# A change to a kernel

A Trainium2 kernel in Tile. Each change is traced through the code before it is run; then its result is given, and at the end why.

## The inputs

From the reference program:

~~~python
kernel_name = 'mk_conv_attn_hybrid_d4_conv_nhwc128_9c205d'
~~~

The reference program's inputs, by name, type and shape:

~~~text
x: float32 [8, 56, 56, 128]
L0_conv_w_in: float32 [128, 128]
L0_conv_b_in: float32 [128]
L0_conv_dw_w: float32 [128, 1, 3, 3]
L0_conv_dw_b: float32 [128]
L0_conv_bn_g: float32 [128]
L0_conv_bn_b: float32 [128]
L0_conv_bn_m: float32 [128]
L0_conv_bn_v: float32 [128]
L0_conv_w_off: float32 [128, 72]
L0_conv_b_off: float32 [72]
L0_conv_w_msk: float32 [128, 36]
L0_conv_b_msk: float32 [36]
L0_conv_w_out: float32 [128, 128]
L0_conv_b_out: float32 [128]
L0_conv_ln1_g: float32 [128]
L0_conv_ln1_b: float32 [128]
L0_conv_w_fc1: float32 [128, 512]
L0_conv_b_fc1: float32 [512]
L0_conv_w_fc2: float32 [512, 128]
L0_conv_b_fc2: float32 [128]
L0_conv_ln2_g: float32 [128]
L0_conv_ln2_b: float32 [128]
L0_conv_gamma1: float32 [128]
L0_conv_gamma2: float32 [128]
L2_attn_W_k: float32 [128, 128]
L2_attn_W_q: float32 [128, 128]
L2_attn_W_v: float32 [128, 128]
L2_attn_W_o: float32 [128, 128]
L2_ffn_gate_w: float32 [64, 128]
L2_ffn_gate_b: float32 [64]
L2_ffn_weight1: float32 [64, 129, 512]
L2_ffn_weight2: float32 [64, 513, 128]
L3_attn_w_in: float32 [384, 128]
L3_attn_w_out: float32 [128, 128]
L3_attn_b_out: float32 [128]
L3_attn_ln_w: float32 [128]
L3_ffn_gate_w: float32 [64, 128]
L3_ffn_gate_b: float32 [64]
L3_ffn_weight1: float32 [64, 129, 512]
L3_ffn_weight2: float32 [64, 513, 128]
~~~

## The kernel

This version passes the check below. Parts that the changes do not touch are left out, as marked.

~~~python
from contextlib import ExitStack
import concourse.bass as bass
import concourse.tile as tile
from concourse import mybir
from concourse._compat import with_exitstack
from concourse.masks import make_identity
F32 = mybir.dt.float32
I32 = mybir.dt.int32
AF = mybir.ActivationFunctionType
ALU = mybir.AluOpType
AX = mybir.AxisListType
PSUM = bass.MemoryType.PSUM
DRAM = bass.MemoryType.DRAM
NB, IH, IW, C = 8, 56, 56, 128
S = IH * IW
T = 112
NT = S // T
GT = 4
NG = NT // GT
QC = GT * T
KT = -(-S // 128)
PW = IW + 2
GRP, NP, CG = 4, 9, 32
GP = GRP * NP
# ... lines 25 to 28 left out
PH, PX, NX = 7, 4, 14
SW = PX + 4
KP = (PH + 4) * SW
R4 = 4 * C
WB, WCOLS, WSTEP, WITER, WEPS = 64, NB * S * C // 64, 9, 5, 0.01
WHALF = WCOLS // 2
HD, DK = 8, 16
H3, D3 = 4, 32
# ... lines 37 to 42 stand in the diff
    nc = tc.nc
    k = Consts()
    k.ident = pool.tile([128, 128], F32, name="ident")
    make_identity(nc, k.ident)
    k.eps = pool.tile([128, 1], F32, name="eps_col")
    nc.vector.memset(k.eps, EPS)
    k.mhalf = pool.tile([128, 32], F32, name="mhalf")
# ... lines 50 to 55 stand in the diff
    nc.sync.dma_start(t, ap.partition_broadcast(parts))
    return t
def col(nc, pool, ap, name):
    n = ap.shape[0] // 128
    t = pool.tile([128, n], F32, name=name)
    with nc.allow_non_contiguous_dma(reason="a small vector over the partitions"):
        nc.sync.dma_start(t, ap.rearrange("(n p) -> p n", p=128))
    return t
def norm_stats(nc, k, pool, x, n, tag):
    st = pool.tile([T, n, 6], F32, tag=tag + "st", name=tag + "st")
    mv = pool.tile([T, n, 2], F32, tag=tag + "mv", name=tag + "mv")
    rs = pool.tile([T, n], F32, tag=tag + "rs", name=tag + "rs")
    for i in range(n):
        nc.vector.bn_stats(st[:, i], x[:, i])
        nc.vector.bn_aggr(mv[:, i], st[:, i])
    nc.scalar.activation(rs, mv[:, :, 1], AF.Sqrt, bias=k.eps[:T])
    nc.vector.reciprocal(rs, rs)
    return mv, rs
def normalize(nc, out, x, mv, rs, i):
# ... lines 75 to 82 left out
def conv_layer(tc, k, x, w, z):
    nc = tc.nc
    n_batch = x.shape[0]
    with ExitStack() as ctx:
        cp = ctx.enter_context(tc.tile_pool(name="l0c", bufs=1))
        dp = ctx.enter_context(tc.tile_pool(name="l0d", bufs=1, space=DRAM))
# ... lines 89 to 94 left out
        q.w_in = cp.tile([C, C], F32, name="w_in")
# ... lines 96 to 98 left out
        q.w_out = cp.tile([C, C], F32, name="w_out")
        nc.sync.dma_start(q.w_out, w["w_out"])
        q.w1 = cp.tile([C, R4], F32, name="w1")
        nc.sync.dma_start(q.w1, w["w_fc1"])
        q.w2 = cp.tile([C, 4, C], F32, name="w2")
        nc.sync.dma_start(q.w2, w["w_fc2"].rearrange("(f p) c -> p f c", p=128))
        q.b1 = col(nc, cp, w["b_fc1"], "b1")
        q.b_out = col(nc, cp, w["b_out"], "b_out")
        q.b2 = col(nc, cp, w["b_fc2"], "b2")
# ... lines 108 to 118 left out
        with ExitStack() as pre:
            ip = pre.enter_context(tc.tile_pool(name="l0i", bufs=1))
# ... lines 121 to 200 left out
                acc = hp.tile([C, IH, IW], F32, name="acc")
# ... lines 202 to 209 left out
                hT = hp.tile([C, PH, PX, T // NX, NX], F32, name="hT")
# ... lines 211 to 268 left out
def advance(gens, n=1):
    for g in list(gens[:n]):
        try:
            next(g)
        except StopIteration:
            gens.remove(g)
def sample_near(tc, k, q, n_batch):
    nc = tc.nc
    with ExitStack() as ctx:
        bp = ctx.enter_context(tc.tile_pool(name="snb", bufs=1))
        op = ctx.enter_context(tc.tile_pool(name="sno", bufs=1))
        xp = ctx.enter_context(tc.tile_pool(name="snx", bufs=3))
        hp = ctx.enter_context(tc.tile_pool(name="snh", bufs=1))
        rp = ctx.enter_context(tc.tile_pool(name="snr", bufs=2))
        wp = ctx.enter_context(tc.tile_pool(name="snw", bufs=2))
        ps = ctx.enter_context(tc.tile_pool(name="sns", bufs=4, space=PSUM))
        pst = ctx.enter_context(tc.tile_pool(name="snt", bufs=2, space=PSUM))
        psp = ctx.enter_context(tc.tile_pool(name="snp", bufs=2, space=PSUM))
        WS = KP * GRP + SW * GRP - (PX - 1) * GRP
# ... lines 288 to 323 left out
                    pr = rp.tile([T, 2 * PX, 3, 3 * GRP], F32, name="pr")[:, : n_r * PX]
# ... lines 325 to 379 left out
        def drain(gens):
            while gens:
                advance(gens, len(gens))
        flight = []
# ... lines 384 to 404 left out
        drain(flight)
def token_norm(nc, k, wp, x, out):
    st = wp.tile([T, GT, 6], F32, name="st")
    mv = wp.tile([T, GT, 2], F32, name="mv")
    rs = wp.tile([T, GT], F32, name="rs")
    ms = wp.tile([T, GT], F32, name="ms")
# ... lines 411 to 458 left out
    nc.scalar.activation(mT, p, AF.Identity, bias=q.b2)
# ... lines 460 to 470 left out
        bp = ctx.enter_context(tc.tile_pool(name="sab", bufs=1))
        wp = ctx.enter_context(tc.tile_pool(name="saw", bufs=1))
        ps = ctx.enter_context(tc.tile_pool(name="sap", bufs=6, space=PSUM))
        idx = bp.tile([T, NT, GP], I32, name="idx")
        wt = bp.tile([T, NT, GP, 4], F32, name="wt4")
        with tc.tile_pool(name="sac", bufs=1) as tp:
            corner_table(tc, k, q, x, n, tp, ps)
        with tc.tile_pool(name="saa", bufs=1) as tp:
# ... lines 479 to 578 left out
    part = bp.tile([T, 1], I32, name="part")
    nc.gpsimd.iota(part, pattern=[[0, 1]], base=0, channel_multiplier=1)
    pf = bp.tile([T, 1], F32, name="pf")
    nc.vector.tensor_copy(pf, part)
    py = bp.tile([T, 1], F32, name="py")
# ... lines 584 to 612 left out
    at = bp.tile([T, 2, NT, GP], F32, name="at")
# ... lines 614 to 637 left out
    row = bp.tile([T, NT, GP], F32, name="row")
# ... lines 639 to 656 left out
    first = (0, -WHALF % WSTEP)
# ... lines 658 to 662 left out
        bp = ctx.enter_context(tc.tile_pool(name="l1b", bufs=1))
        wp = ctx.enter_context(tc.tile_pool(name="l1w", bufs=3))
        sp = ctx.enter_context(tc.tile_pool(name="l1s", bufs=2))
        ps = ctx.enter_context(tc.tile_pool(name="l1p", bufs=3, space=PSUM))
        ps1 = ctx.enter_context(tc.tile_pool(name="l1p1", bufs=1, space=PSUM))
        ps2 = ctx.enter_context(tc.tile_pool(name="l1p2", bufs=2, space=PSUM))
# ... lines 669 to 677 left out
        tot = bp.tile([2 * WB, 1], F32, name="tot")
# ... lines 679 to 717 left out
        mean = bp.tile([2 * WB, 1], F32, name="mean")
# ... lines 719 to 723 left out
        sq = bp.tile([WB, WB], F32, name="sq")
# ... lines 725 to 727 left out
        ones = bp.tile([WB, WB], F32, name="ones")
        nc.vector.memset(ones, 1.0)
        p = ps.tile([WB, 1], F32, tag="m", name="p_norm")
        nc.tensor.matmul(p, ones, ssum, start=True, stop=True)
# ... lines 732 to 758 left out
        both = bp.tile([2 * WB, 2 * WB], F32, name="both")
# ... lines 760 to 783 left out
def load_tokens(nc, dst, src):
    nc.sync.dma_start(dst, src.rearrange("(t p) c -> p t c", p=T))
def norm_and_transpose(nc, k, pool, ps, tag, x, xn, xT):
    mv, rs = norm_stats(nc, k, pool, x, NT, "nt")
# ... lines 788 to 803 left out
    n_b = yv.shape[1]
    with ExitStack() as ctx:
        cp = ctx.enter_context(tc.tile_pool(name="akc", bufs=1))
        bp = ctx.enter_context(tc.tile_pool(name="akb", bufs=2))
        ps = ctx.enter_context(tc.tile_pool(name="akp", bufs=6, space=PSUM))
# ... lines 809 to 821 left out
            mv = bp.tile([T, NT, 2], F32, name="mv")
            st = bp.tile([T, NT, 6], F32, name="st")
# ... lines 824 to 827 left out
            xT = bp.tile([C, S], F32, name="xT")
            for g in range(NG):
                xn = bp.tile([T, GT, C], F32, name="xn")
# ... lines 831 to 868 left out
            sq = bp.tile([128, 2 * KT * 4, DK], F32, name="sq", bufs=1)
            v = va.rearrange("p g t j d -> p (g t j) d")[:, :, :DK]
            nc.gpsimd.tensor_tensor(sq, v, v, ALU.mult)
            top = bp.tile([128, 2 * KT * 4], F32, name="top")
# ... lines 873 to 878 left out
        one = cp.tile([1, 1], F32, name="top_1")
        nc.vector.tensor_reduce(one, p, AX.X, ALU.max)
        p = ps.tile([128, 1], F32, tag="m", name="p_low")
        nc.tensor.matmul(p, k.ones, one, start=True, stop=True)
# ... lines 883 to 887 left out
    rs = pool.tile([T, n], F32, name="rs")
# ... lines 889 to 893 left out
    n_b = yv.shape[1]
    with ExitStack() as ctx:
        kp = ctx.enter_context(tc.tile_pool(name="atk", bufs=2))
        bp = ctx.enter_context(tc.tile_pool(name="atb", bufs=1))
        wp = ctx.enter_context(tc.tile_pool(name="atw", bufs=2))
        ep = ctx.enter_context(tc.tile_pool(name="ate", bufs=5))
# ... lines 900 to 902 left out
        parts = [(n, g) for n in range(n_b) for g in range(2)]
# ... lines 904 to 906 left out
        xn = bp.tile([T, NT, C], F32, name="xn")
        pr = bp.tile([E, S], F32, name="pr")
        sel = bp.tile([E, S], F32, name="sel")
        pooled = bp.tile([C, E], F32, name="pooled")
# ... lines 911 to 961 left out
            st = wp.tile([T, GT, 6], F32, name="st")
            mv = wp.tile([T, GT, 2], F32, name="mv")
# ... lines 964 to 971 left out
            xT = wp.tile([C, QC], F32, name="xT")
# ... lines 973 to 982 left out
        def choose(n):
            select_tokens(nc, wp, pr, sel)
            nc.sync.dma_start(sel_out[n], sel)
            yield
            yield
            yield
            for c in range(NG):
                p = psm.tile([T, GT, E], F32, tag="m", name="p_sel")
                for i in range(GT):
                    t = c * GT + i
                    nc.tensor.transpose(
                        p[:, i], sel[:, t * T : (t + 1) * T], k.ident[:E, :E]
                    )
                sT = wp.tile([T, GT, E], F32, name="sT")
                nc.vector.tensor_copy(sT, p)
                yield
                p = psm.tile([C, E], F32, tag="m", name="p_pool")
                for i in range(GT):
                    nc.tensor.matmul(
                        p, xn[:, c * GT + i], sT[:, i], start=(i == 0), stop=(i == GT - 1)
                    )
                if c == 0:
                    nc.vector.tensor_copy(pooled, p)
                else:
                    nc.vector.tensor_tensor(pooled, pooled, p, ALU.add)
                yield
            nc.sync.dma_start(pool_out[n], pooled)
# ... lines 1010 to 1045 left out
    n_b = yv.shape[1]
    with tc.For_i(0, n_b) as n:
        with tc.tile_pool(name="tok1", bufs=1) as tp:
# ... lines 1049 to 1091 left out
        bp = ctx.enter_context(tc.tile_pool(name="anb", bufs=1))
        wp = ctx.enter_context(tc.tile_pool(name="anw", bufs=3))
# ... lines 1094 to 1100 left out
        qT = bp.tile([128, S], F32, name="qT")
        nc.vector.tensor_scalar(qT, kT, w.one16, None, ALU.subtract)
        part = bp.tile([T, NT, 4, 4], F32, name="part")
        top = bp.tile([T, NT, 4, 32], F32, name="top")
# ... lines 1105 to 1169 left out
    top = wp.tile([E, 1], F32, name="top")
    nc.vector.tensor_reduce(top, pr, AX.X, ALU.max, negate=True)
    tot = wp.tile([E, 1], F32, name="tot")
    nc.scalar.activation(pr, pr, AF.Exp, bias=top, accum_out=tot)
    nc.vector.reciprocal(tot, tot)
    nc.vector.tensor_scalar(pr, pr, tot, None, ALU.mult)
    best = wp.tile([E, 8], F32, name="best")
    nc.vector.max(best, pr)
    nc.vector.match_replace(out=sel, in_to_replace=best, in_values=pr, imm_value=-1.0)
    nc.vector.scalar_tensor_tensor(sel, sel, 0.0, pr, ALU.is_lt, ALU.mult)
def route(tc, k, t_sb, gate_w, gate_b, pool_out, sel_out):
    nc = tc.nc
    with ExitStack() as ctx:
        bp = ctx.enter_context(tc.tile_pool(name="rtb", bufs=1))
        wp = ctx.enter_context(tc.tile_pool(name="rtw", bufs=2))
        ps = ctx.enter_context(tc.tile_pool(name="rtp", bufs=4, space=PSUM))
        ps1 = ctx.enter_context(tc.tile_pool(name="rtp1", bufs=1, space=PSUM))
        xn = bp.tile([T, NT, C], F32, name="xn")
        xT = bp.tile([C, S], F32, name="xT")
        norm_and_transpose(nc, k, wp, ps, "m", t_sb, xn, xT)
        pr = bp.tile([E, S], F32, name="pr")
        for c in range(NG):
            cols = slice(c * QC, (c + 1) * QC)
            p = ps.tile([E, QC], F32, tag="m", name="p_g")
            nc.tensor.matmul(p, gate_w, xT[:, cols], start=True, stop=True)
            nc.vector.tensor_scalar(pr[:, cols], p, gate_b, None, ALU.add)
        sel = bp.tile([E, S], F32, name="sel")
        select_tokens(nc, wp, pr, sel)
        nc.sync.dma_start(sel_out, sel)
        acc = ps1.tile([C, E], F32, name="acc")
        for g in range(NG):
            p = ps.tile([T, GT, E], F32, tag="m", name="p_sel")
            for i in range(GT):
                t = g * GT + i
                nc.tensor.transpose(
                    p[:, i], sel[:, t * T : (t + 1) * T], k.ident[:E, :E]
                )
            sT = wp.tile([T, GT, E], F32, name="sT")
            nc.scalar.copy(sT, p)
            for i in range(GT):
                t = g * GT + i
                nc.tensor.matmul(
                    acc, xn[:, t], sT[:, i], start=(t == 0), stop=(t == NT - 1)
                )
# ... lines 1214 to 1268 stand in the diff
        bp = ctx.enter_context(tc.tile_pool(name="spb", bufs=1))
        ps = ctx.enter_context(tc.tile_pool(name="spp", bufs=3, space=PSUM))
        sel = bp.tile([E, S], F32, name="sel")
        nc.sync.dma_start(sel, sel_in)
        oe = bp.tile([E, C], F32, name="oe")
        nc.scalar.dma_start(oe, out_in)
        for g in range(NG):
            p = ps.tile([T, GT, C], F32, tag="m", name="p_s")
            for i in range(GT):
                t = g * GT + i
                nc.tensor.matmul(
                    p[:, i], sel[:, t * T : (t + 1) * T], oe, start=True, stop=True
                )
            tiles = slice(g * GT, (g + 1) * GT)
            nc.vector.tensor_tensor(t_sb[:, tiles], t_sb[:, tiles], p, ALU.add)
def linear_context(tc, k, w, t_sb, xT_out, ctx_out, max_out):
    nc = tc.nc
    with ExitStack() as ctx:
        bp = ctx.enter_context(tc.tile_pool(name="lcb", bufs=1))
        wp = ctx.enter_context(tc.tile_pool(name="lcw", bufs=3))
        ps = ctx.enter_context(tc.tile_pool(name="lcp", bufs=4, space=PSUM))
        ps1 = ctx.enter_context(tc.tile_pool(name="lcp1", bufs=1, space=PSUM))
        xn = bp.tile([T, NT, C], F32, name="xn")
        xT = bp.tile([C, S], F32, name="xT")
        norm_and_transpose(nc, k, wp, ps, "m", t_sb, xn, xT)
        nc.sync.dma_start(xT_out, xT)
        part = bp.tile([C, NG], F32, name="part")
# ... lines 1296 to 1324 left out
def context_weights(tc, k, w, pool, ctx_in, max_in):
    nc = tc.nc
    n_b = ctx_in.shape[0]
    cw = pool.tile([C, C], F32, name="cw")
    with ExitStack() as ctx:
        bp = ctx.enter_context(tc.tile_pool(name="cwb", bufs=1))
        ps = ctx.enter_context(tc.tile_pool(name="cwp", bufs=1, space=PSUM))
        parts = bp.tile([C, n_b, C + 1], F32, name="parts")
        nc.sync.dma_start(parts, ctx_in.rearrange("n c e -> c n e"))
        tops = bp.tile([C, n_b], F32, name="tops")
        with nc.allow_non_contiguous_dma(reason="a few maxima of each channel"):
            nc.sync.dma_start(tops, max_in.rearrange("n c o -> c (n o)"))
        top = bp.tile([C, 1], F32, name="top")
        nc.vector.tensor_reduce(top, tops, AX.X, ALU.max, negate=True)
        nc.scalar.activation(tops, tops, AF.Exp, bias=top)
        tot = bp.tile([C, C + 1], F32, name="tot")
        nc.vector.memset(tot, 0.0)
        for b in range(n_b):
            nc.vector.scalar_tensor_tensor(
                tot, parts[:, b], tops[:, b : b + 1], tot, ALU.mult, ALU.add
            )
        den = bp.tile([C, 1], F32, name="den")
        nc.vector.reciprocal(den, tot[:, C : C + 1])
        blk = bp.tile([C, C], F32, name="blk")
        nc.vector.memset(blk, 0.0)
        for h in range(H3):
            r = slice(h * D3, (h + 1) * D3)
            nc.vector.tensor_scalar(
                blk[r, r], tot[r, r], den[r], 1.0 / (n_b * S), ALU.mult, ALU.mult
            )
        p = ps.tile([C, C], F32, name="p_blk")
        nc.tensor.transpose(p, blk, k.ident)
        blkT = bp.tile([C, C], F32, name="blkT")
        nc.vector.tensor_copy(blkT, p)
        p = ps.tile([C, C], F32, name="p_cw")
        nc.tensor.matmul(p, blkT, w.w_out, start=True, stop=True)
        nc.vector.tensor_copy(cw, p)
    return cw
def linear_attention(tc, k, w, cw, t_sb, xT_in):
    nc = tc.nc
    G = GT * H3
    with ExitStack() as ctx:
# ... lines 1367 to 1372 left out
        for g in range(NG):
# ... lines 1374 to 1391 left out
            qT = wp.tile([C, QC], F32, name="qT")
            transpose_group(nc, k, ps, "m", qT, q, nc.scalar.copy)
            p = ps.tile([T, GT, C], F32, tag="m", name="p_y")
            for i in range(GT):
                nc.tensor.matmul(
                    p[:, i], qT[:, i * T : (i + 1) * T], cw, start=True, stop=True
                )
            nc.vector.tensor_tensor(
                y[:, g * GT : (g + 1) * GT],
                p,
                w.b_out.unsqueeze(1).to_broadcast([T, GT, C]),
                ALU.add,
            )
        mv, rs = norm_stats(nc, k, bp, y, NT, "la")
        for t in range(NT):
            normalize(nc, y[:, t], y[:, t], mv, rs, t)
        nc.vector.tensor_tensor(
# ... lines 1409 to 1414 stand in the diff
    raw = pool.tile([128, m, 128], F32, name=name + "_raw")
    nc.sync.dma_start(raw, ap.rearrange("(m p) c -> p m c", p=128))
    for i in range(m):
        p = ps.tile([128, 128], F32, tag="tr", name="p_tr")
        nc.tensor.transpose(p, raw[:, i], k.ident)
        nc.vector.tensor_copy(t[:, i * 128 : (i + 1) * 128], p)
    return t
def gate_weights(nc, k, pool, ps, gate_w, gate_b, name):
    raw = pool.tile([E, C], F32, name=name + "_raw")
    nc.sync.dma_start(raw, gate_w)
    p = ps.tile([C, E], F32, tag="tr", name="p_tr")
# ... lines 1426 to 1434 stand in the diff
    n_b = out.shape[0]
    with ExitStack() as ctx:
        cp = ctx.enter_context(tc.tile_pool(name="tlc", bufs=1))
        dp = ctx.enter_context(tc.tile_pool(name="tld", bufs=1, space=DRAM))
        t_a = dp.tile([n_b, S, C], F32, name="t_a")
        t_b = dp.tile([n_b, S, C], F32, name="t_b")
        t_c = dp.tile([n_b, S, C], F32, name="t_c")
        kT_d = dp.tile([n_b, 2, 128, S], F32, name="kT_d")
        va_d = dp.tile([n_b, 2, 128, KT * 128], F32, name="va_d")
        xT_d = dp.tile([n_b, C, S], F32, name="xT_d")
        ctx_d = dp.tile([n_b, C, C + 1], F32, name="ctx_d")
        max_d = dp.tile([n_b, C, 1], F32, name="max_d")
        sel_d = [dp.tile([n_b, E, S], F32, name=f"sel_d{i}") for i in range(2)]
        pool_d = [dp.tile([n_b, C, E], F32, name=f"pool_d{i}") for i in range(2)]
        oe_d = [dp.tile([n_b, E, C], F32, name=f"oe_d{i}") for i in range(2)]
        w = Consts()
        with tc.tile_pool(name="tlp", bufs=2, space=PSUM) as ps:
            wkT = transposed(nc, k, cp, ps, a["L2_attn_W_k"], "wkT")
            w.wk = cp.tile([C, HD, 32], F32, name="wk")
# ... lines 1454 to 1456 left out
            )
            w.wv = wkT
            w.wo = transposed(nc, k, cp, ps, a["L2_attn_W_o"], "wo")
            w.w_in = transposed(nc, k, cp, ps, a["L3_attn_w_in"], "w_in")
            w.w_out = transposed(nc, k, cp, ps, a["L3_attn_w_out"], "w_out")
            gates = [
                gate_weights(
                    nc, k, cp, ps, a[f"L{i}_ffn_gate_w"], a[f"L{i}_ffn_gate_b"], f"gate{i}"
# ... lines 1465 to 1507 stand in the diff
    dp = ctx.enter_context(tc.tile_pool(name="between", bufs=1, space=DRAM))
    n_b = a["x"].shape[0]
    k = make_consts(tc, cp)
    z = dp.tile([IH, n_b, IW, C], F32, name="z")
    y = dp.tile([IH, n_b, IW, C], F32, name="y")
    w = {n.removeprefix("L0_conv_"): v for n, v in a.items() if n.startswith("L0_")}
    conv_layer(tc, k, a["x"], w, z)
    whiten_layer(tc, k, z, y)
    token_layers(tc, k, a, y, out.rearrange("n h w c -> n (h w) c"))
_L0 = [
    "w_in", "b_in", "dw_w", "dw_b", "bn_g", "bn_b", "bn_m", "bn_v", "w_off", "b_off",
    "w_msk", "b_msk", "w_out", "b_out", "ln1_g", "ln1_b", "w_fc1", "b_fc1", "w_fc2",
    "b_fc2", "ln2_g", "ln2_b", "gamma1", "gamma2",
]
_FFN = ["gate_w", "gate_b", "weight1", "weight2"]
# ... lines 1523 to 1530 left out
_OUT = ((NB, IH, IW, C), "float32")
# ... lines 1532 to 1551 left out
~~~

## The check

Each version is built for the chip and then run in the instruction-level simulator with its race detector on. The run must end, and the outputs must be finite and agree with the reference within bounds. A version can fail by a data race, a semaphore race, a deadlock, NaN or inf, wrong values, a read of memory that it has not written, or a refusal by the build. The simulator fills memory that was never written with NaN and refuses most reads of bytes that still belong to an earlier tile. Tile gives a tile its slot at its first write; tiles of one tag take their slots in the order in which the code first writes them, while other ready work may be reordered; a deadlock over slots is found when the kernel is built. The race detector takes semaphore waits and drains, with what follows from them, as order. Queue order serves between TensorE's matmuls and transposes, except in the row-tile case below; on another engine it does not order a compute instruction's write after an earlier compute instruction's read, whatever the distance. It also counts as data races, when nothing orders them, two engines on one PSUM bank and 32-partition quadrant, reads included; two matmuls from different row tiles of one tiling mode into one bank and quadrant; and two Pool instructions in which different Q7 cores both read or both write the same 16 partitions, the cores being counted from each operand's start partition. A wait on an engine's compute instruction covers its earlier compute instructions. Most reads of SBUF or PSUM bytes last written under another tensor's name are refused, padding included.

## Change 1, to the kernel above

~~~diff
--- before.py
+++ after.py
@@ -37,6 +37,8 @@
 E, HID, EG = 64, 512, 4
 EPS = 1e-5
 SMALL = 60.0
+BOUND = 40.0
+TG, NTT = 4, NB * S // 128
 class Consts:
     pass
 def make_consts(tc, pool):
@@ -50,6 +52,11 @@
     nc.vector.memset(k.mhalf, -0.5)
     k.ones = pool.tile([1, 128], F32, name="ones_row")
     nc.vector.memset(k.ones, 1.0)
+    k.ones_c = pool.tile([128, 1], F32, name="ones_col")
+    nc.vector.memset(k.ones_c, 1.0)
+    k.rows4 = pool.tile([EG, EG, 32], F32, name="rows4")
+    nc.vector.tensor_copy(k.rows4, k.ident[:EG, :EG].unsqueeze(2).to_broadcast([EG, EG, 32]))
+    k.rows4 = k.rows4.rearrange("p a b -> p (a b)")
     return k
 def row_bc(nc, pool, ap, parts, name):
     t = pool.tile([parts, ap.shape[-1]], F32, name=name)
@@ -1214,55 +1221,6 @@
         out = wp.tile([C, E], F32, name="pooled")
         nc.vector.tensor_copy(out, acc)
         nc.sync.dma_start(pool_out, out)
-def experts(tc, k, pooled, weight1, weight2, out):
-    nc = tc.nc
-    n_b = pooled.shape[0]
-    with ExitStack() as ctx:
-        cp = ctx.enter_context(tc.tile_pool(name="exc", bufs=1))
-        wp = ctx.enter_context(tc.tile_pool(name="exw", bufs=3))
-        ps = ctx.enter_context(tc.tile_pool(name="exp", bufs=2, space=PSUM))
-        x = cp.tile([C, n_b, E], F32, name="x")
-        nc.sync.dma_start(x, pooled.rearrange("n c e -> c n e"))
-        for e0 in range(0, E, EG):
-            es = slice(e0, e0 + EG)
-            w1 = wp.tile([C, EG, HID], F32, name="w1")
-            nc.sync.dma_start(w1, weight1[es, :C, :].rearrange("e d h -> d e h"))
-            b1 = wp.tile([1, EG, HID], F32, name="b1")
-            nc.scalar.dma_start(b1, weight1[es, C : C + 1, :].rearrange("e d h -> d e h"))
-            w2 = wp.tile([128, EG, 4, C], F32, name="w2")
-            for i in range(EG):
-                nc.sync.dma_start(
-                    w2[:, i],
-                    weight2[e0 + i, :HID, :].rearrange("(f p) o -> p f o", p=128),
-                )
-            b2 = wp.tile([1, EG, C], F32, name="b2")
-            nc.scalar.dma_start(
-                b2, weight2[es, HID : HID + 1, :].rearrange("e d o -> d e o")
-            )
-            p = ps.tile([128, EG, 4, n_b], F32, tag="h", name="p_h")
-            for i in range(EG):
-                for f in range(4):
-                    cols = slice(f * 128, (f + 1) * 128)
-                    nc.tensor.matmul(
-                        p[:, i, f], w1[:, i, cols], x[:, :, e0 + i], start=True, stop=False
-                    )
-                    nc.tensor.matmul(
-                        p[:, i, f], b1[:, i, cols], k.ones[:, :n_b], start=False, stop=True
-                    )
-            h = wp.tile([128, EG, 4, n_b], F32, name="h")
-            nc.scalar.activation(h, p, AF.Gelu)
-            p = ps.tile([n_b, EG, C], F32, tag="o", name="p_o")
-            for i in range(EG):
-                for f in range(4):
-                    nc.tensor.matmul(
-                        p[:, i], h[:, i, f], w2[:, i, f], start=(f == 0), stop=False
-                    )
-                nc.tensor.matmul(
-                    p[:, i], k.ones[:, :n_b], b2[:, i], start=False, stop=True
-                )
-            o = wp.tile([n_b, EG, C], F32, name="o")
-            nc.vector.tensor_copy(o, p)
-            nc.sync.dma_start(out[:, es, :], o)
 def spread(tc, t_sb, sel_in, out_in):
     nc = tc.nc
     with ExitStack() as ctx:
@@ -1409,6 +1367,419 @@
             y, y, w.ln_w.unsqueeze(1).to_broadcast([T, NT, C]), ALU.mult
         )
         nc.vector.tensor_tensor(t_sb, t_sb, y, ALU.add)
+def pieces(lo, n):
+    out = []
+    while n:
+        b, at = divmod(lo, S)
+        m = min(n, S - at)
+        out.append((b, at, m))
+        lo, n = lo + m, n - m
+    return out
+def staggered(gens):
+    flight = []
+    for g in gens:
+        flight.append(g)
+        advance(flight, len(flight))
+    while flight:
+        advance(flight, len(flight))
+def flat_tiles(ap):
+    return ap.rearrange("n s c -> (n s) c").rearrange("(i p) c -> p i c", p=128)
+def expert_layer(tc, k, wp, x, weight1, weight2, out, between=None):
+    nc = tc.nc
+    n_b = out.shape[0]
+    with ExitStack() as ctx:
+        cp = ctx.enter_context(tc.tile_pool(name="elc", bufs=1))
+        hp = ctx.enter_context(tc.tile_pool(name="elh", bufs=2))
+        ps = ctx.enter_context(tc.tile_pool(name="elp", bufs=2, space=PSUM))
+        o_all = cp.tile([128, E // EG, C], F32, name="o_all")
+        def group(g):
+            e0 = g * EG
+            es = slice(e0, e0 + EG)
+            w1 = wp.tile([C, EG, HID], F32, name="w1")
+            nc.sync.dma_start(w1, weight1[es, :C, :].rearrange("e d h -> d e h"))
+            b1 = hp.tile([EG, HID], F32, name="b1")
+            nc.scalar.dma_start(b1, weight1[es, C, :])
+            w2 = wp.tile([128, EG, 4, C], F32, name="w2")
+            for i in range(EG):
+                nc.sync.dma_start(
+                    w2[:, i],
+                    weight2[e0 + i, :HID, :].rearrange("(f p) o -> p f o", p=128),
+                )
+            b2 = hp.tile([EG, C], F32, name="b2")
+            nc.scalar.dma_start(b2, weight2[es, HID, :])
+            if between is not None:
+                between(g)
+            yield
+            p = ps.tile([128, HID], F32, tag="h", name="p_h")
+            for i in range(EG):
+                r = slice(32 * i, 32 * i + 32)
+                nc.tensor.matmul(p[r], x[:, e0 + i], w1[:, i], start=True, stop=False)
+            for i in range(EG):
+                r = slice(32 * i, 32 * i + 32)
+                nc.tensor.matmul(p[r], k.rows4[:, r], b1, start=False, stop=True)
+            h = hp.tile([128, HID], F32, name="h")
+            nc.scalar.activation(h, p, AF.Gelu)
+            yield
+            p = ps.tile([128, 4, 128], F32, tag="t", name="p_ht")
+            for f in range(4):
+                nc.tensor.transpose(p[:, f], h[:, f * 128 : (f + 1) * 128], k.ident)
+            hT = hp.tile([128, 4, 128], F32, name="hT")
+            nc.vector.tensor_copy(hT, p)
+            yield
+            p = ps.tile([128, C], F32, tag="o", name="p_o")
+            for f in range(4):
+                for i in range(EG):
+                    r = slice(32 * i, 32 * i + 32)
+                    nc.tensor.matmul(
+                        p[r], hT[:, f, r], w2[:, i, f], start=(f == 0), stop=False
+                    )
+            for i in range(EG):
+                r = slice(32 * i, 32 * i + 32)
+                nc.tensor.matmul(p[r], k.rows4[:, r], b2, start=False, stop=True)
+            nc.vector.tensor_copy(o_all[:, g], p)
+        staggered(group(g) for g in range(E // EG))
+        ov = out.rearrange("n (g i) c -> i n g c", i=EG)
+        for i in range(EG):
+            nc.scalar.dma_start(ov[i], o_all[32 * i : 32 * i + n_b])
+def load_experts(nc, pool, oe_in):
+    oe = pool.tile([2 * E, NB // 2, C], F32, name="oe")
+    for h in range(2):
+        nc.scalar.dma_start(
+            oe[E * h : E * h + E],
+            oe_in.rearrange("(m h) e c -> h e m c", h=2)[h],
+        )
+    return oe
+def spread_group(nc, pool, p, g, sel_in, oe):
+    at = 0
+    sel = pool.tile([2 * E, TG * 128], F32, name="sel")
+    parts = []
+    for b, a, m in pieces(g * TG * 128, TG * 128):
+        rows = slice(E * (b % 2), E * (b % 2) + E)
+        nc.sync.dma_start(sel[rows, at : at + m], sel_in[b, :, a : a + m])
+        while m:
+            n = min(m, 128 - at % 128)
+            parts.append((at, n, rows, b // 2))
+            at, m = at + n, m - n
+    yield
+    for at, n, rows, m in parts:
+        nc.tensor.matmul(
+            p[at % 128 : at % 128 + n, at // 128],
+            sel[rows, at : at + n],
+            oe[rows, m],
+            start=True,
+            stop=True,
+        )
+def group_stats(nc, k, wp, t, tag):
+    st = wp.tile([128, TG, 6], F32, tag=tag + "st", name=tag + "st")
+    mv = wp.tile([128, TG, 2], F32, tag=tag + "mv", name=tag + "mv")
+    rs = wp.tile([128, TG], F32, tag=tag + "rs", name=tag + "rs")
+    ms = wp.tile([128, TG], F32, tag=tag + "ms", name=tag + "ms")
+    for i in range(TG):
+        nc.vector.bn_stats(st[:, i], t[:, i])
+        nc.vector.bn_aggr(mv[:, i], st[:, i])
+    nc.vector.tensor_scalar(rs, mv[:, :, 1], EPS, None, ALU.add)
+    nc.gpsimd.tensor_tensor(rs, rs, k.mhalf[:, :TG], ALU.pow)
+    nc.vector.scalar_tensor_tensor(ms, mv[:, :, 0], -1.0, rs, ALU.mult, ALU.mult)
+    return rs, ms
+def bounded_sums(tc, k, w, t, sel_in, oe_in, qT_out, total):
+    nc = tc.nc
+    with ExitStack() as ctx:
+        bp = ctx.enter_context(tc.tile_pool(name="bsb", bufs=1))
+        sp = ctx.enter_context(tc.tile_pool(name="bss", bufs=3))
+        wp = ctx.enter_context(tc.tile_pool(name="bsw", bufs=3))
+        ps = ctx.enter_context(tc.tile_pool(name="bsp", bufs=3, space=PSUM))
+        ps2 = ctx.enter_context(tc.tile_pool(name="bsq", bufs=2, space=PSUM))
+        ps1 = ctx.enter_context(tc.tile_pool(name="bsa", bufs=1, space=PSUM))
+        xns = []
+        for i in range(4):
+            xn = bp.tile([128, TG, 132], F32, name=f"xn{i}")
+            nc.gpsimd.memset(xn[:, :, C : C + 1], 1.0)
+            xns.append(xn)
+        acc = ps1.tile([C, C + 1], F32, name="acc")
+        oe = load_experts(nc, bp, oe_in)
+        def group(g):
+            tg = t[:, g * TG : (g + 1) * TG]
+            p = ps.tile([128, TG, C], F32, tag="a", name="p_s")
+            yield from spread_group(nc, sp, p, g, sel_in, oe)
+            nc.vector.tensor_tensor(tg, tg, p, ALU.add)
+            rs, ms = group_stats(nc, k, wp, tg, "b")
+            yield
+            xn = xns[g % 4]
+            for i in range(TG):
+                nc.gpsimd.tensor_scalar(
+                    xn[:, i, :C],
+                    tg[:, i],
+                    rs[:, i : i + 1],
+                    ms[:, i : i + 1],
+                    ALU.mult,
+                    ALU.add,
+                )
+            yield
+            p = ps.tile([C, TG, 128], F32, tag="a", name="p_xt")
+            for i in range(TG):
+                nc.tensor.transpose(p[:, i], xn[:, i, :C], k.ident)
+            xT = wp.tile([C, TG, 128], F32, name="xT")
+            nc.scalar.copy(xT, p)
+            yield
+            p = ps2.tile([128, TG, 2 * C], F32, tag="qk", name="p_qk")
+            for i in range(TG):
+                nc.tensor.matmul(
+                    p[:, i], xT[:, i], w.w_in[:, : 2 * C], start=True, stop=True
+                )
+            e = wp.tile([128, TG, 2 * C], F32, name="e")
+            nc.scalar.activation(e, p, AF.Exp, bias=w.bound)
+            yield
+            for i in range(TG):
+                nc.tensor.matmul(
+                    acc,
+                    e[:, i, C:],
+                    xn[:, i, : C + 1],
+                    start=(g == 0 and i == 0),
+                    stop=(g == NTT // TG - 1 and i == TG - 1),
+                )
+            r = wp.tile([128, TG * H3], F32, name="r")
+            q = wp.tile([128, TG, C], F32, name="q", bufs=2)
+            nc.vector.tensor_reduce(
+                r.rearrange("p (a h) -> p a h", h=H3),
+                e[:, :, :C].rearrange("p a (h d) -> p a h d", d=D3),
+                AX.X,
+                ALU.add,
+            )
+            nc.vector.reciprocal(r, r)
+            nc.vector.tensor_tensor(
+                q.rearrange("p a (h d) -> p a h d", d=D3),
+                e[:, :, :C].rearrange("p a (h d) -> p a h d", d=D3),
+                r.rearrange("p (a h) -> p a h", h=H3)
+                .unsqueeze(3)
+                .to_broadcast([128, TG, H3, D3]),
+                ALU.mult,
+            )
+            yield
+            p = ps.tile([C, TG, 128], F32, tag="a", name="p_qt")
+            for i in range(TG):
+                nc.tensor.transpose(p[:, i], q[:, i], k.ident)
+            qT = wp.tile([C, TG * 128], F32, name="qT", bufs=2)
+            nc.scalar.copy(qT, p.rearrange("c a b -> c (a b)"))
+            nc.sync.dma_start(qT_out[:, g * TG * 128 : (g + 1) * TG * 128], qT)
+        staggered(group(g) for g in range(NTT // TG))
+        nc.vector.tensor_copy(total, acc)
+def output_weights(tc, k, w, total, cw2):
+    nc = tc.nc
+    with ExitStack() as ctx:
+        bp = ctx.enter_context(tc.tile_pool(name="owb", bufs=1))
+        ps = ctx.enter_context(tc.tile_pool(name="owp", bufs=1, space=PSUM))
+        p = ps.tile([C, C], F32, name="p_ut")
+        nc.tensor.transpose(p, total[:, :C], k.ident)
+        uT = bp.tile([C, C], F32, name="uT")
+        nc.vector.tensor_copy(uT, p)
+        den = bp.tile([C, 1], F32, name="den")
+        nc.vector.reciprocal(den, total[:, C : C + 1])
+        p = ps.tile([C, C], F32, name="p_uv")
+        nc.tensor.matmul(p, uT, w.w_in[:, 2 * C :], start=True, stop=True)
+        blk = bp.tile([C, C], F32, name="blk")
+        nc.vector.memset(blk, 0.0)
+        for h in range(H3):
+            r = slice(h * D3, (h + 1) * D3)
+            nc.vector.tensor_scalar(
+                blk[r, r], p[r, r], den[r], D3**-0.5 / (NTT * 128), ALU.mult, ALU.mult
+            )
+        p = ps.tile([C, C], F32, name="p_bt")
+        nc.tensor.transpose(p, blk, k.ident)
+        blkT = bp.tile([C, C], F32, name="blkT")
+        nc.vector.tensor_copy(blkT, p)
+        p = ps.tile([C, C], F32, name="p_cw")
+        nc.tensor.matmul(p, blkT, w.w_out, start=True, stop=True)
+        cw = cw2[:, :C]
+        nc.vector.scalar_tensor_tensor(cw, w.b_out2, 1.0 / H3, p, ALU.mult, ALU.add)
+        mean = bp.tile([C, 1], F32, name="mean")
+        nc.vector.tensor_reduce(mean, cw, AX.X, ALU.add)
+        nc.vector.tensor_scalar(mean, mean, -1.0 / C, None, ALU.mult)
+        nc.vector.tensor_scalar(cw, cw, mean, None, ALU.add)
+        nc.vector.tensor_tensor(cw2[:, C:], cw, w.ln_w2, ALU.mult)
+def outputs_and_routes(tc, k, w, cw2, gate, t, qT_in, t_out, sel_out, x, scale):
+    nc = tc.nc
+    gate_w, gate_b = gate
+    tv = flat_tiles(t_out)
+    rows = t_out.rearrange("n s c -> (n s) c")
+    with ExitStack() as ctx:
+        bp = ctx.enter_context(tc.tile_pool(name="orb", bufs=1))
+        sp = ctx.enter_context(tc.tile_pool(name="ors", bufs=1))
+        pp = ctx.enter_context(tc.tile_pool(name="orr", bufs=2))
+        wp = ctx.enter_context(tc.tile_pool(name="orw", bufs=3))
+        ps = ctx.enter_context(tc.tile_pool(name="orp", bufs=4, space=PSUM))
+        ps2 = ctx.enter_context(tc.tile_pool(name="orq", bufs=2, space=PSUM))
+        first = bp.tile([128, 1], F32, name="first")
+        nc.gpsimd.memset(first[:E], 0.0)
+        nc.gpsimd.memset(first[E:], float(S))
+        prs = {}
+        late = []
+        def group(g):
+            cols = slice(g * TG * 128, (g + 1) * TG * 128)
+            qT = wp.tile([C, TG, 128], F32, name="qT", bufs=4)
+            nc.sync.dma_start(qT, qT_in[:, cols].rearrange("c (a b) -> c a b", a=TG))
+            yield
+            p = ps2.tile([128, TG, 2 * C], F32, tag="y", name="p_y")
+            for i in range(TG):
+                nc.tensor.matmul(p[:, i], qT[:, i], cw2, start=True, stop=True)
+            sq = wp.tile([128, C], F32, name="sq")
+            rs = wp.tile([128, TG], F32, name="rs")
+            for i in range(TG):
+                nc.scalar.activation(
+                    sq, p[:, i, :C], AF.Square, accum_out=rs[:, i : i + 1]
+                )
+            nc.vector.tensor_scalar(rs, rs, 1.0 / C, EPS, ALU.mult, ALU.add)
+            nc.gpsimd.tensor_tensor(rs, rs, k.mhalf[:, :TG], ALU.pow)
+            tg = t[:, g * TG : (g + 1) * TG]
+            yield
+            for i in range(TG):
+                nc.vector.scalar_tensor_tensor(
+                    tg[:, i], p[:, i, C:], rs[:, i : i + 1], tg[:, i], ALU.mult, ALU.add
+                )
+            nc.sync.dma_start(tv[:, g * TG : (g + 1) * TG], tg)
+            rs, ms = group_stats(nc, k, wp, tg, "o")
+            yield
+            xn = wp.tile([128, TG, C], F32, name="xn")
+            for i in range(TG):
+                nc.gpsimd.tensor_scalar(
+                    xn[:, i],
+                    tg[:, i],
+                    rs[:, i : i + 1],
+                    ms[:, i : i + 1],
+                    ALU.mult,
+                    ALU.add,
+                )
+            yield
+            p = ps.tile([C, TG, 128], F32, tag="a", name="p_xt")
+            for i in range(TG):
+                nc.tensor.transpose(p[:, i], xn[:, i], k.ident)
+            xT = wp.tile([C, TG * 128], F32, name="xT")
+            nc.scalar.copy(xT, p.rearrange("c a b -> c (a b)"))
+            yield
+            p = ps.tile([128, TG * 128], F32, tag="a", name="p_g")
+            at = 0
+            for b, a, m in pieces(g * TG * 128, TG * 128):
+                if b // 2 not in prs:
+                    prs[b // 2] = pp.tile([128, S], F32, name="pr")
+                r = slice(E * (b % 2), E * (b % 2) + E)
+                nc.tensor.matmul(
+                    p[r, at : at + m], gate_w, xT[:, at : at + m], start=True, stop=True
+                )
+                nc.scalar.activation(
+                    prs[b // 2][r, a : a + m],
+                    p[r, at : at + m],
+                    AF.Identity,
+                    bias=gate_b[r],
+                )
+                at += m
+                if b % 2 and a + m == S:
+                    late.append(choose(b // 2))
+        def choose(m):
+            pr = prs.pop(m)
+            best = wp.tile([128, 8], F32, name="best")
+            nc.vector.max(best, pr)
+            yield
+            idx = wp.tile([128, 8], mybir.dt.uint32, name="idx")
+            nc.vector.max_index(idx, best, pr)
+            ntop = wp.tile([128, 1], F32, name="ntop")
+            nc.vector.tensor_scalar(ntop, best[:, :1], -1.0, None, ALU.mult)
+            ex = sp.tile([128, S], F32, name="ex")
+            tot = wp.tile([128, 1], F32, name="tot")
+            nc.scalar.activation(ex, pr, AF.Exp, bias=ntop, accum_out=tot)
+            vals = wp.tile([128, 8], F32, name="vals")
+            nc.scalar.activation(vals, best, AF.Exp, bias=ntop)
+            yield
+            at = wp.tile([128, 8], F32, name="at")
+            nc.vector.tensor_copy(at, idx)
+            nc.vector.tensor_scalar(at, at, first, float(2 * m * S), ALU.add, ALU.add)
+            row = wp.tile([128, 8], I32, name="row")
+            nc.vector.tensor_copy(row, at)
+            got = sp.tile([128, 8, C], F32, name="got")
+            for j in range(8):
+                nc.gpsimd.indirect_dma_start(
+                    out=got[:, j],
+                    out_offset=None,
+                    in_=rows,
+                    in_offset=bass.IndirectOffsetOnAxis(ap=row[:, j : j + 1], axis=0),
+                )
+            yield
+            nc.vector.match_replace(
+                out=pr, in_to_replace=best, in_values=pr, imm_value=-3e38
+            )
+            yield
+            nc.vector.scalar_tensor_tensor(ex, pr, -1e38, ex, ALU.is_lt, ALU.mult)
+            for h in range(2):
+                nc.sync.dma_start(sel_out[2 * m + h], ex[E * h : E * h + E])
+            nc.vector.reciprocal(scale[:, m : m + 1], tot)
+            nc.vector.tensor_scalar(vals, vals, scale[:, m : m + 1], None, ALU.mult)
+            yield
+            st = wp.tile([128, 8, 6], F32, name="cst")
+            mv = wp.tile([128, 8, 2], F32, name="cmv")
+            for j in range(8):
+                nc.vector.bn_stats(st[:, j], got[:, j])
+                nc.vector.bn_aggr(mv[:, j], st[:, j])
+            rs = wp.tile([128, 8], F32, name="crs")
+            nc.vector.tensor_scalar(rs, mv[:, :, 1], EPS, None, ALU.add)
+            nc.gpsimd.tensor_tensor(rs, rs, k.mhalf[:, :8], ALU.pow)
+            yield
+            nc.vector.tensor_tensor(rs, rs, vals, ALU.mult)
+            pool = wp.tile([128, C], F32, name="pool")
+            for j in range(8):
+                nc.vector.tensor_scalar(
+                    got[:, j], got[:, j], mv[:, j, :1], rs[:, j : j + 1],
+                    ALU.subtract, ALU.mult,
+                )
+            nc.vector.tensor_reduce(
+                pool, got.rearrange("p j c -> p c j"), AX.X, ALU.add
+            )
+            yield
+            p = ps.tile([C, 2, E], F32, tag="a", name="p_pool")
+            nc.tensor.transpose(p.rearrange("c h e -> c (h e)"), pool, k.ident)
+            nc.vector.tensor_copy(
+                x[:, :, 2 * m : 2 * m + 2], p.rearrange("c h e -> c e h")
+            )
+        flight = []
+        for g in range(NTT // TG):
+            flight.append(group(g))
+            advance(flight, len(flight))
+            advance(late, len(late))
+        while flight or late:
+            advance(flight, len(flight))
+            advance(late, len(late))
+def last_spread(tc, k, t, sel_in, oe_in, scale, out):
+    nc = tc.nc
+    ov = flat_tiles(out)
+    with ExitStack() as ctx:
+        sp = ctx.enter_context(tc.tile_pool(name="lss", bufs=3))
+        ps = ctx.enter_context(tc.tile_pool(name="lsp", bufs=6, space=PSUM))
+        bp = ctx.enter_context(tc.tile_pool(name="lsb", bufs=1))
+        oe = load_experts(nc, bp, oe_in)
+        for m in range(NB // 2):
+            nc.vector.tensor_scalar(
+                oe[:, m], oe[:, m], scale[:, m : m + 1], None, ALU.mult
+            )
+        def group(g):
+            tg = t[:, g * TG : (g + 1) * TG]
+            p = ps.tile([128, TG, C], F32, tag="a", name="p_s")
+            yield from spread_group(nc, sp, p, g, sel_in, oe)
+            nc.vector.tensor_tensor(tg, tg, p, ALU.add)
+            nc.scalar.dma_start(ov[:, g * TG : (g + 1) * TG], tg)
+        staggered(group(g) for g in range(NTT // TG))
+def key_bound(tc, k, w, pool, small):
+    nc = tc.nc
+    with tc.tile_pool(name="kbp", bufs=1, space=PSUM) as ps:
+        sq = pool.tile([C, 2 * C], F32, name="kb_sq")
+        nc.vector.tensor_tensor(sq, w.w_in[:, : 2 * C], w.w_in[:, : 2 * C], ALU.mult)
+        p = ps.tile([1, 2 * C], F32, name="p_kb")
+        nc.tensor.matmul(p, k.ones_c, sq, start=True, stop=True)
+        top = pool.tile([1, 2], F32, name="kb_top")
+        nc.vector.tensor_reduce(top[:, :1], p, AX.X, ALU.max)
+        nc.vector.tensor_scalar(top[:, :1], top[:, :1], C * 1.01, 1e-30, ALU.mult, ALU.add)
+        nc.gpsimd.tensor_tensor(top[:, 1:], top[:, :1], k.mhalf[:1, :1], ALU.pow)
+        nc.vector.tensor_tensor(top[:, :1], top[:, :1], top[:, 1:], ALU.mult)
+        nc.vector.tensor_scalar(small, top[:, :1], BOUND, None, ALU.is_le)
+        p = ps.tile([128, 1], F32, name="p_kc")
+        nc.tensor.matmul(p, k.ones, top[:, :1], start=True, stop=True)
+        nc.vector.tensor_scalar(w.bound, p, -1.0, None, ALU.mult)
 def transposed(nc, k, pool, ps, ap, name):
     m = ap.shape[0] // 128
     t = pool.tile([128, m * 128], F32, name=name)
@@ -1426,9 +1797,10 @@
     nc.tensor.transpose(p, raw, k.ident[:E, :E])
     t = pool.tile([C, E], F32, name=name)
     nc.vector.tensor_copy(t, p)
-    b = pool.tile([E, 1], F32, name=name + "_b")
+    b = pool.tile([2 * E, 1], F32, name=name + "_b")
     with nc.allow_non_contiguous_dma(reason="one bias on each partition"):
-        nc.sync.dma_start(b, gate_b.unsqueeze(1))
+        nc.sync.dma_start(b[:E], gate_b.unsqueeze(1))
+        nc.sync.dma_start(b[E:], gate_b.unsqueeze(1))
     return t, b
 def token_layers(tc, k, a, y, out):
     nc = tc.nc
@@ -1465,43 +1837,86 @@
                 )
                 for i in (2, 3)
             ]
-        w.b_out = row_bc(nc, cp, a["L3_attn_b_out"], T, "b_out")
-        w.ln_w = row_bc(nc, cp, a["L3_attn_ln_w"], T, "ln_w")
+        w.b_out2 = row_bc(nc, cp, a["L3_attn_b_out"], 128, "b_out")
+        w.ln_w2 = row_bc(nc, cp, a["L3_attn_ln_w"], 128, "ln_w")
+        w.b_out, w.ln_w = w.b_out2[:T], w.ln_w2[:T]
+        w.bound = cp.tile([128, 1], F32, name="bound")
+        fits = cp.tile([1, 1], I32, name="fits")
+        key_bound(tc, k, w, cp, fits)
         w.one16 = cp.tile([128, 1], F32, name="one16")
         nc.vector.tensor_reduce(w.one16, k.ident[:, DK::32], AX.X, ALU.add)
         yv = y.rearrange("(t a) n w c -> a n w t c", a=2)
         low = cp.tile([128, 1], F32, name="low")
         small = cp.tile([1, 1], I32, name="small")
         attention_keys(tc, k, w, yv, kT_d, va_d, low, small)
-        dest = (t_a, *gates[0], pool_d[0], sel_d[0])
+        dest = (t_a, gates[0][0], gates[0][1][:E], pool_d[0], sel_d[0])
         taken = nc.values_load(small[0:1, 0:1], min_val=0, max_val=1)
         with tc.If(taken > 0) as both:
             attend(tc, k, w, low, yv, kT_d, va_d, *dest)
         with both.Else():
             attend_any(tc, k, w, yv, kT_d, va_d, *dest)
-        experts(tc, k, pool_d[0], a["L2_ffn_weight1"], a["L2_ffn_weight2"], oe_d[0])
-        with tc.For_i(0, n_b) as n:
-            with tc.tile_pool(name="tok2", bufs=1) as tp:
-                t = tp.tile([T, NT, C], F32, name="t")
-                load_tokens(nc, t, t_a[n])
-                spread(tc, t, sel_d[0][n], oe_d[0][n])
-                nc.sync.dma_start(t_b[n].rearrange("(t p) c -> p t c", p=T), t)
-                linear_context(tc, k, w, t, xT_d[n], ctx_d[n], max_d[n])
-        cw = context_weights(tc, k, w, cp, ctx_d, max_d)
-        with tc.For_i(0, n_b) as n:
-            with tc.tile_pool(name="tok3", bufs=1) as tp:
-                t = tp.tile([T, NT, C], F32, name="t")
-                load_tokens(nc, t, t_b[n])
-                linear_attention(tc, k, w, cw, t, xT_d[n])
-                nc.sync.dma_start(t_c[n].rearrange("(t p) c -> p t c", p=T), t)
-                route(tc, k, t, *gates[1], pool_d[1][n], sel_d[1][n])
-        experts(tc, k, pool_d[1], a["L3_ffn_weight1"], a["L3_ffn_weight2"], oe_d[1])
-        with tc.For_i(0, n_b) as n:
-            with tc.tile_pool(name="tok4", bufs=1) as tp:
-                t = tp.tile([T, NT, C], F32, name="t")
-                load_tokens(nc, t, t_c[n])
-                spread(tc, t, sel_d[1][n], oe_d[1][n])
-                nc.sync.dma_start(out[n].rearrange("(t p) c -> p t c", p=T), t)
+        qT_d = dp.tile([C, n_b * S], F32, name="qT_d")
+        tp = ctx.enter_context(tc.tile_pool(name="tlt", bufs=1))
+        t = tp.tile([128, NTT, C], F32, name="t_all")
+        x = tp.tile([C, E, 32], F32, name="x")
+        nc.gpsimd.memset(x, 0.0)
+        scale = tp.tile([128, n_b // 2], F32, name="scale")
+        xr = tp.tile([C, n_b, E], F32, name="xr")
+        nc.sync.dma_start(xr, pool_d[0].rearrange("n c e -> c n e"))
+        nc.vector.tensor_copy(x[:, :, :n_b], xr.rearrange("c n e -> c e n"))
+        tin = flat_tiles(t_a)
+        def some_tokens(g):
+            if g % 2 == 0 and g < 14:
+                part = slice(14 * g, 14 * g + 28)
+                nc.sync.dma_start(t[:, part], tin[:, part])
+        with tc.tile_pool(name="tle", bufs=3) as ep:
+            expert_layer(
+                tc,
+                k,
+                ep,
+                x,
+                a["L2_ffn_weight1"],
+                a["L2_ffn_weight2"],
+                oe_d[0],
+                some_tokens,
+            )
+        bounded = nc.values_load(fits[0:1, 0:1], min_val=0, max_val=1)
+        with tc.If(bounded > 0) as both:
+            with tc.tile_pool(name="tlu", bufs=1) as up:
+                total = up.tile([C, C + 1], F32, name="total")
+                bounded_sums(tc, k, w, t, sel_d[0], oe_d[0], qT_d, total)
+                cw2 = up.tile([C, 2 * C], F32, name="cw2")
+                output_weights(tc, k, w, total, cw2)
+                outputs_and_routes(
+                    tc, k, w, cw2, gates[1], t, qT_d, t_c, sel_d[1], x, scale
+                )
+        with both.Else():
+            with tc.For_i(0, n_b) as n:
+                with tc.tile_pool(name="tok2", bufs=1) as up:
+                    tn = up.tile([T, NT, C], F32, name="t")
+                    load_tokens(nc, tn, t_a[n])
+                    spread(tc, tn, sel_d[0][n], oe_d[0][n])
+                    nc.sync.dma_start(t_b[n].rearrange("(t p) c -> p t c", p=T), tn)
+                    linear_context(tc, k, w, tn, xT_d[n], ctx_d[n], max_d[n])
+            with tc.tile_pool(name="tok5", bufs=1) as up:
+                cw = context_weights(tc, k, w, up, ctx_d, max_d)
+                with tc.For_i(0, n_b) as n:
+                    with tc.tile_pool(name="tok3", bufs=1) as vp:
+                        tn = vp.tile([T, NT, C], F32, name="t")
+                        load_tokens(nc, tn, t_b[n])
+                        linear_attention(tc, k, w, cw, tn, xT_d[n])
+                        nc.sync.dma_start(t_c[n].rearrange("(t p) c -> p t c", p=T), tn)
+                        gw, gb = gates[1]
+                        route(tc, k, tn, gw, gb[:E], pool_d[1][n], sel_d[1][n])
+            nc.sync.dma_start(t, flat_tiles(t_c))
+            nc.sync.dma_start(xr, pool_d[1].rearrange("n c e -> c n e"))
+            nc.vector.tensor_copy(x[:, :, :n_b], xr.rearrange("c n e -> c e n"))
+            nc.vector.memset(scale, 1.0)
+        with tc.tile_pool(name="tlf", bufs=3) as ep:
+            expert_layer(
+                tc, k, ep, x, a["L3_ffn_weight1"], a["L3_ffn_weight2"], oe_d[1]
+            )
+        last_spread(tc, k, t, sel_d[1], oe_d[1], scale, out)
 @with_exitstack
 def conv_attn_hybrid_kernel(ctx, tc, a, out):
     cp = ctx.enter_context(tc.tile_pool(name="const", bufs=1))
~~~

### Trace

1. Hunks in order.
- Constants: `BOUND = 40.0`, `TG = 4`, `NTT = 8*3136/128 = 196`, so 49 groups of 512 tokens.
- `make_consts`: `k.ones_c` [128,1] and `k.rows4` [4,128], built from `k.ident`.
- `experts` is removed, with its pools `exc`, `exw`, `exp`.
- New helpers: `pieces`, `staggered`, `flat_tiles`, `expert_layer` (PSUM tags h, t, o), `load_experts`, `spread_group`, `group_stats`, `bounded_sums` (tags a, qk, acc), `output_weights`, `outputs_and_routes` (tags a, y), `last_spread`, `key_bound`.
- `gate_weights`: bias `b` becomes [128,1], loaded twice.
- `token_layers`: 128-row `b_out2` and `ln_w2`, `bound`, `fits`, resident `t_all`, `x`, `scale`, `xr`, DRAM `qT_d`, an If/Else on `fits`, then `expert_layer` and `last_spread`.

2. PSUM banks. `expert_layer`: h 2048 B, t 2048 B, o 512 B, two slots each, 6 banks. `bounded_sums`: tag a 3×1, `p_qk` 4·256·4 = 4096 B so 2×2, `acc` 516 B so 1, total 8. `output_weights`: four names, 4. `outputs_and_routes`: 4 + 2×2 = 8. `last_spread`: 6. `key_bound`: 2, after `tlp` closes. Each slice `p[:, i]` of `p_qk` and `p_y` is 1024 B at 0, 1024, 2048, 3072, inside one bank. All fit.

3. SBUF per partition. Resident: `t_all` 100352, `x` 8192, `xr` 2048, about 110.6 KB. `expert_layer` adds w1 and w2 3×16384, `o_all` 8192, `elh` about 13.3 KB, reaching about 181 KB. `outputs_and_routes` adds `pr` 25088, `ex` 12544, `got` 4096, `orw` about 26 KB, reaching about 180 KB. The printed constants add under 10 KB against about 208 KiB. Pools of the Else branch are partly left out, so that total cannot be formed.

4. First writers. `some_tokens(g)` for g = 0, 2, …, 12 loads 0:28, 28:56, …, 168:196, which covers all of `t`. `x` is zeroed whole before columns `:8` are filled. `xn[:, :, C:C+1]` is set to 1; readers take `:C` and `:C+1`, never the padding 129..131. `scale` is written for m = 0..3 in `choose`, or by the memset in Else. `o_all[:, g]` is written on all 128 partitions for g = 0..15. No unwritten read here.

5. `expert_layer` accumulation. Do four open groups in one bank clear one another? Expert i writes `p[32i:32i+32]`, its own quadrant. The Trainium skill, PSUM — Partial Sum Buffer, states that a first matmul clears bits only on the quadrants it writes and that groups in different quadrants are independent. The bias matmul uses `k.rows4[:, r]`, where row i holds ones in columns 32i..32i+31, so it adds the bias of expert i. Every stationary and moving operand starts at partition 0, so only row tile 0 is used. `ov[i]` is [8,16,128] and matches `o_all[32*i:32*i+8]`. This closes.

6. `spread_group`, by hand. `p` is `[128, TG, C]` fp32, 2048 B, a single bank. `rows` is 0:64 for even batches and 64:128 for odd ones; `sel[rows, …]` and `oe[rows, m]` both start there, which fixes the row tile.
- g = 0: tokens 0..511, batch 0, four parts of 128, K = 64, M = 128, row tile 0 only.
- g = 6: tokens 3072..3583, boundary 3136 at `at = 64`. Parts: (0, 64, rows 0:64) into `p[0:64, 0]`; (64, 64, rows 64:128) into `p[64:128, 0]`; then three 128-wide parts from rows 64:128. The two 64×64 matmuls write different quadrants. The first and the third share quadrants 0–1 but differ in tile shape, so this group is not clearly counted.
- g = 12: tokens 6144..6655, boundary 6272 at `at = 128`. `pieces` gives (1, 3008, 128) and (2, 0, 384). Part one: `sel[64:128, 0:128]`, `oe[64:128, 0]` into `p[0:128, 0]`. Part two: `sel[0:64, 128:256]`, `oe[0:64, 1]` into `p[0:128, 1]`. Both are K = 64, M = 128, one tiling mode, from row tiles 64 and 0, into the same bank on all four quadrants.
- g = 24: boundary 12544 − 12288 = 256, the same pattern between parts two and three. g = 36: 18816 − 18432 = 384, the same again.
- g = 48: batch 7 only, row tile 64.

7. What orders the two matmuls of g = 12? They are consecutive in `for at, n, rows, m in parts`, with no reader of `p` between them; `tensor_tensor(tg, tg, p, ALU.add)` comes after all four. They write disjoint columns, so no data dependence joins them. Part two waits for its own `sel` DMA and for `oe`. For its slot, that DMA waits at most for the release by group 9's matmuls, which precede part one. These two TensorE instructions get queue order only, and the check does not accept queue order across row tiles of one tiling mode in one bank and quadrant. The PSUM page cited in step 5 warns that different row tiles must not access one bank together and that software has to synchronise them. This is an unordered bank conflict. It is reached in `bounded_sums` if `fits` is 1, and in `last_spread` on either branch.

8. Slots. In `bounded_sums`, `advance` steps the oldest group first. Each tag-a tile and `p_qk` is written and read within one stage. `xns[g % 4]` is written at tick g+2 and last read at tick g+5; group g+4 writes it at tick g+6. `e` (3 slots) and `q` (2 slots) live two stages. In `outputs_and_routes`, `p_y` lives from stage 1 to stage 2 with two slots, and the older reader is emitted first. `pr` has two slots, and `choose` ends in eight ticks while a batch pair spans about 12 groups. No cycle appears.

9. Pool instructions. `memset(first[:E])` and `memset(first[E:])` write partitions 0–63 and 64–127, which do not overlap. The `pow` and `tensor_scalar` operands all start at partition 0 and are all in SBUF, so the same core serves the same partitions throughout.

10. `p_g` matmuls: `gate_w` and `xT` have K = 128, row tile 0; outputs start at partition 0 or 64 with `gate_b[r]` aligned. The gather index is `idx + first + 2mS`, at most 3135 + 3136 + 18816 = 25087, inside `rows`. `choose(m)` is queued after the group holding the last token of batch 2m+1 has stored `tg` three stages earlier, so gathered rows are written.

11. Values. `w.bound` is −sqrt(1.01·C·max column norm²); with `fits`, exponents lie within −80..0, so the sums stay nonzero in fp32. The four head softmaxes sum to 4, which matches `b_out2 · 1/H3`. The weights that decide `fits` are not printed.

12. Weighing. Banks, slots and first writers close, and no printed line forces a refusal, though the Else-branch SBUF total stays open. The cross-row-tile pair of steps 6 and 7 is present on every schedule and on both branches, first at g = 12. The forecast is a PSUM bank data race in `spread_group`.

Verdict before the run: it fails with a data race (chance of passing: 14 in 100).

### Result

The version failed with a data race.

~~~text
PsumBankConflict: PSUM bank conflict (core 0): PE WRITE(p_s_75447) and the earlier PE WRITE(p_s_75447) both use PSUM bank 2, partitions 0-31, and nothing orders them: the earlier instruction is PE instruction #32162 and engine PE is only synchronized with PE instructions through #32149. PSUM collision: two Tensor Engine matmuls from different row tiles (stationary operands at SBUF partitions 64 and 0, tiling mode 64x128) write the same PSUM bank quadrant (partitions 0-127 and 0-127) without ordering. The PE array runs different row tiles of one tiling mode concurrently; on trn2 this is NRT error 1004 (PSUM_COLLISION) at 4 or more fp32 columns per matmul and silently wrong sums at 1-2 columns.
Prior Instruction I-75486 :  PE Matmult wait:S[Activation_49]>=7242 out=[dt.float32@p_s_75447_set:[[512, 128], [1, 128]]] in=[dt.float32@oe_74861_set+32768:[[512, 64], [1, 128]], dt.float32@sel_75448_set+32768:[[512, 64], [1, 128]]] start_tensor_calc=True stop_tensor_calc=True tile_size=(64, 128) tile_position=(64, 0) 
Current Instruction I-75487 :  PE Matmult wait:S[DMAHW2_49]>=1552 out=[dt.float32@p_s_75447_set+128:[[512, 128], [1, 128]]] in=[dt.float32@oe_74861_set+128:[[512, 64], [1, 128]], dt.float32@sel_75448_set+128:[[512, 64], [1, 128]]] start_tensor_calc=True stop_tensor_calc=True tile_size=(64, 128) tile_position=(0, 0) 
~~~

## Trying a fix

Steps 6 and 7 found it: I-75486 and I-75487 are the first two parts of g = 12 in `spread_group`, row tiles 64 then 0, both writing `p_s`. A repair must remove the row-tile change; zeros in the unused half of `sel` permit K = 128 throughout.

~~~diff
--- before.py
+++ after.py
@@ -1457,14 +1457,16 @@
         rows = slice(E * (b % 2), E * (b % 2) + E)
         nc.sync.dma_start(sel[rows, at : at + m], sel_in[b, :, a : a + m])
+        other = slice(E - rows.start, 2 * E - rows.start)
+        nc.vector.memset(sel[other, at : at + m], 0.0)
         while m:
             n = min(m, 128 - at % 128)
-            parts.append((at, n, rows, b // 2))
+            parts.append((at, n, b // 2))
             at, m = at + n, m - n
     yield
-    for at, n, rows, m in parts:
+    for at, n, m in parts:
         nc.tensor.matmul(
             p[at % 128 : at % 128 + n, at // 128],
-            sel[rows, at : at + n],
-            oe[rows, m],
+            sel[:, at : at + n],
+            oe[:, m],
             start=True,
             stop=True,
~~~

Every matmul of `spread_group` now starts at partition 0 with K = 128, so no two row tiles remain in either caller. Each column of `sel` has one half loaded and the other zeroed, and `load_experts` fills all 128 rows of `oe`, so the extra products are zero. No tile grows; the new `memset` only waits for the slot of group g - 3. What remains is a fault in later code that the stop at g = 12 hid. Chance of passing: 77 in 100.

The patched version passed the check.

The run confirms the cure in the simulator; the patched version was not run on a chip. It adds no order between matmuls: the row-tile change is gone. "A repair must remove the row-tile change" is too strong, since a separate PSUM tile for each row tile, or a wait between the two matmuls, would also do. Given up are the 64-row operands, and `sel` is half cleared in all 49 groups, although seven cross a batch boundary. The check reported no fault in later code on the branches that it ran; a branch that was not taken was not tested.

## Why change 1 failed

The rule comes from the message and from the Trainium skill, PSUM — Partial Sum Buffer, which agree: different row tiles of one tiling mode must not write one bank and quadrant unordered, even on disjoint columns. At 128 fp32 columns a chip would raise error 1004. Before the change, `spread` handled one batch at a time, with `sel` and `oe` on partitions 0–63, so its matmuls all used row tile 0.

The trace in hindsight. Steps 6 and 7 decided it.

Step 3 is false in "printed constants add under 10 KB". The transposed weights with their `_raw` tiles, `wk`, the gates, `b_out2`, `ln_w2`, `kb_sq`, `ident`, `ones`, `rows4` and `mhalf` come to at least 12416 B. The build still found space.

Step 9's "throughout" does not hold for `memset(first[E:])`. Counted from partition 64, cores 0–3 serve partitions 64–127 there, while cores 4–7 serve them in the 128-row `pow` and `tensor_scalar` instructions. The check reported no race from it.

The doubt on g = 6 is likely settled for the checker only: in the failing run that group comes earlier and was not reported, and in the patched version it has a single row tile. The successful build settles the Else-branch space total, which rested on left-out lines. Step 11 rested on unprinted weights; the outputs of the patched version agreed with the reference. The conflict in `last_spread` was not seen in a run: the failing run likely stopped in `bounded_sums`, and the patch mends both callers.

To carry over. When matmul operands start at different partitions and the outputs share one PSUM bank, list each matmul's row tile and tile size in the trips that use more than one row tile, here those that cross a batch boundary. Two row tiles of one mode that write one bank and quadrant with nothing but queue order between them can collide even on disjoint columns.
